# A change to a kernel

A Trainium2 kernel in Tile. Each change is traced through the code before it is run; then its result is given, and at the end why.

## The inputs

The reference program's inputs, by name, type and shape:

~~~text
L0_attn_x: float32 [4, 512, 1024]
L0_ffn_W_base: float32 [1024, 1024]
L0_ffn_b_base: float32 [1024]
L0_ffn_W_gate: float32 [8, 1024]
L0_ffn_A: float32 [8, 16, 1024]
L0_ffn_B: float32 [8, 1024, 16]
L1_attn_wq_a: float32 [256, 1024]
L1_attn_q_a_ln_w: float32 [256]
L1_attn_wq_b: float32 [4096, 256]
L1_attn_wkv_a: float32 [128, 1024]
L1_attn_kv_a_ln_w: float32 [64]
L1_attn_wkv_b: float32 [6144, 64]
L1_attn_wo: float32 [1024, 4096]
L1_ffn_W: float32 [1024, 1024]
L1_ffn_b: float32 [1024]
L1_ffn_A: float32 [8, 16, 1024]
L1_ffn_B: float32 [8, 1024, 16]
L1_ffn_router_W: float32 [8, 1024]
L1_ffn_router_b: float32 [8]
~~~

## The kernel

This version passes the check below.

~~~python
import math
from contextlib import ExitStack
import concourse.bass as bass
import concourse.tile as tile
from concourse import mybir
from concourse.masks import make_causal_mask, make_identity
from concourse._compat import with_exitstack
F32 = mybir.dt.float32
FR = mybir.dt.float32r
AF = mybir.ActivationFunctionType
ALU = mybir.AluOpType
AX = mybir.AxisListType
PSUM = bass.MemoryType.PSUM
DRAM = bass.MemoryType.DRAM
P = 128
NB, S, D = 4, 512, 1024
NT = NB * S // P
TPB = S // P
ND = D // P
E, R = 8, 16
ER = E * R
H, NOPE, ROPE, VD, KVR, QR = 32, 64, 64, 128, 64, 256
HG = 8
NG = H // HG
HQ = 4
Q_START, Q_END = 34 + 144 + 1, S - 1
LORA_SCALE = 32 / 16
MSCALE = 0.1 * 1.0 * math.log(128.0) + 1.0
SM_SCALE = (NOPE + ROPE) ** (-0.5) * MSCALE * MSCALE
NEG = -1.0e30
GW = 32
NGR = D // GW
W0_COLS = ((0, 392), (392, 776), (776, 1160))
W1_COLS = ((0, 384), (384, 768), (768, 1152))
@with_exitstack
def block_kernel(ctx: ExitStack, tc: tile.TileContext, a: dict, out: bass.AP):
    nc = tc.nc
    V, A, G, T = nc.vector, nc.scalar, nc.gpsimd, nc.tensor
    const = ctx.enter_context(tc.tile_pool(name="const", bufs=1))
    small = ctx.enter_context(tc.tile_pool(name="small", bufs=3))
    dram = ctx.enter_context(tc.tile_pool(name="scratch", bufs=1, space=DRAM))
    xpool = tc.tile_pool(name="xres", bufs=1, side="right")
    xp = xpool.__enter__()
    x = xp.tile([P, NT, D], F32, name="x")
    x_in = a["x"].rearrange("(t p) d -> p t d", p=P)
    for j in range(TPB):
        for n in range(NB):
            t = n * TPB + j
            nc.sync.dma_start(out=x[:, t, :], in_=x_in[:, t, :])
    first = const.tile([P, 1], F32, name="first")
    V.memset(first, 1.0)
    A.activation(first, first, AF.Sqrt)
    ident = const.tile([P, P], F32, name="ident")
    make_identity(nc, ident)
    rank = const.tile([P, E], F32, name="rank")
    for e in range(E):
        G.memset(rank[:, e : e + 1], float(E - e))
    same_col = const.tile([P, GW], F32, name="same_col")
    V.tensor_copy(same_col, ident[:, 0:GW])
    for n in range(1, NB):
        V.tensor_tensor(same_col, same_col, ident[:, n * GW : (n + 1) * GW], ALU.add)
    same_n = const.tile([P, NB], F32, name="same_n")
    V.tensor_reduce(same_n, ident.rearrange("p (n l) -> p n l", n=NB), AX.X, ALU.add)
    def f32(t):
        return t.bitcast(F32)
    def rsqrt(v, n, eps, name="y2", bufs=3):
        ve = small.tile([P, n], F32, name="ve")
        V.tensor_scalar(ve, v, float(eps), None, ALU.add)
        root = small.tile([P, n], F32, name="root")
        A.activation(root, ve, AF.Sqrt)
        y = small.tile([P, n], F32, name="y")
        V.reciprocal(y, root)
        t = small.tile([P, n], F32, name="nt")
        V.tensor_tensor(t, y, y, ALU.mult)
        V.tensor_tensor(t, t, ve, ALU.mult)
        V.tensor_scalar(t, t, -0.5, 1.5, ALU.mult, ALU.add)
        y2 = small.tile([P, n], F32, name=name, bufs=bufs)
        V.tensor_tensor(y2, y, t, ALU.mult)
        return y2
    def statistics(xs, tag="", bufs=3, junk=()):
        n = len(xs)
        mv = small.tile([P, n, 2], F32, name=f"mv{tag}", bufs=bufs)
        for k, xt in enumerate(xs):
            if k < len(junk):
                nm = small.tile([P, 1], F32, name="nm")
                A.activation(junk[k], xt, AF.Identity, scale=-1.0 / D, accum_out=nm)
                sq = small.tile([P, 1], F32, name="sq")
                A.activation(junk[k], xt, AF.Square, bias=nm, accum_out=sq)
                V.tensor_scalar(mv[:, k, 0:1], nm, -1.0, None, ALU.mult)
                V.tensor_scalar(mv[:, k, 1:2], sq, 1.0 / D, None, ALU.mult)
                continue
            st = small.tile([P, 2, 6], F32, name="st")
            for c in range(2):
                V.bn_stats(st[:, c, :], xt[:, c * 512 : (c + 1) * 512])
            V.bn_aggr(mv[:, k, :], st)
        return mv, rsqrt(mv[:, :, 1], n, 1e-5, f"rstd{tag}", bufs)
    def normalise(dst, xt, mv, rstd, k):
        V.tensor_scalar(dst, xt, mv[:, k, 0:1], rstd[:, k : k + 1], ALU.subtract, ALU.mult)
    def split_psum(hi, lo, src):
        A.copy(hi, src)
        V.tensor_tensor(lo, src, f32(hi), ALU.subtract)
    def matmul3(ps, ah, al, bh, bl, start, stop, **kw):
        T.matmul(ps, lhsT=al, rhs=bh, start=start, stop=False, **kw)
        T.matmul(ps, lhsT=ah, rhs=bl, start=False, stop=False, **kw)
        T.matmul(ps, lhsT=ah, rhs=bh, start=False, stop=stop, **kw)
    def transposed(h, pools, ptp, sums=None):
        hp_, lp_ = pools
        hi = hp_.tile([P, ND, P], FR, name="hTh")
        lo = lp_.tile([P, ND, P], FR, name="hTl")
        for half in range(2):
            pt = ptp.tile([P, 4, P], F32, name="pt")
            for c in range(4):
                ch = half * 4 + c
                T.transpose(pt[:, c, :], h[:, ch * P : (ch + 1) * P], ident)
            part = slice(half * 4, half * 4 + 4)
            split_psum(hi[:, part, :], lo[:, part, :], pt)
            if sums is not None:
                dst, r0, r1 = sums
                V.tensor_reduce(dst[:, part, :], pt[:, :, r0:r1], AX.X, ALU.add)
        return hi, lo
    def broadcast_rows(pool, src, n, name):
        t = pool.tile([P, n], F32, name=name)
        nc.sync.dma_start(out=t, in_=src.partition_broadcast(P))
        return t
    def load_split(pool, stage, src, shape, name, eng=None):
        raw = stage.tile(shape, F32, name="stage")
        nc.sync.dma_start(out=raw, in_=src)
        hi = pool.tile(shape, FR, name=f"{name}_h")
        lo = pool.tile(shape, FR, name=f"{name}_l")
        A.copy(hi, raw)
        (eng or V).tensor_tensor(lo, raw, f32(hi), ALU.subtract)
        return hi, lo
    GA, GB = 20, 12
    NQA, NQ = GA // 4, NGR // 4
    wpools, aside = ExitStack(), ExitStack()
    with tc.tile_pool(name="a_hTB", bufs=1) as hTBp, tc.tile_pool(name="a_WB", bufs=GB // 4) as WBp, \
            tc.tile_pool(name="a_work", bufs=2) as wk:
        hTAp = aside.enter_context(tc.tile_pool(name="a_hTA", bufs=1))
        WAp = aside.enter_context(tc.tile_pool(name="a_WA", bufs=NQA))
        hTA = hTAp.tile([P, GA, S], F32, name="hTA")
        hTB = hTBp.tile([P, GB, S], F32, name="hTB")
        def hT(g):
            return hTA[:, g, :] if g < GA else hTB[:, g - GA, :]
        def weights(gram, eng):
            masked = wk.tile([P, 4 * NB, GW], F32, name="masked")
            V.tensor_tensor(masked, gram.rearrange("p g (n l) -> p (g n) l", n=NB),
                            same_col.unsqueeze(1).to_broadcast([P, 4 * NB, GW]), ALU.mult)
            sc = wk.tile([P, 4, NB], F32, name="sc")
            V.tensor_reduce(sc.rearrange("p g n -> p (g n)"), masked, AX.X, ALU.add)
            top = small.tile([P, 4, 1], F32, name="top")
            V.tensor_reduce(top, sc, AX.X, ALU.max)
            ex = wk.tile([P, 4, NB], F32, name="ex")
            V.tensor_tensor(ex, sc, top.to_broadcast([P, 4, NB]), ALU.subtract)
            A.activation(ex, ex, AF.Exp, scale=1.0 / math.sqrt(S))
            den = small.tile([P, 4, 1], F32, name="den")
            V.tensor_reduce(den, ex, AX.X, ALU.add)
            rden = small.tile([P, 4, 1], F32, name="rden")
            V.reciprocal(rden, den)
            pr = wk.tile([P, 4, NB], F32, name="pr")
            V.tensor_tensor(pr, ex, rden.to_broadcast([P, 4, NB]), ALU.mult)
            V.tensor_tensor(pr, pr, same_n.unsqueeze(1).to_broadcast([P, 4, NB]), ALU.add)
            wt = wk.tile([P, 4 * NB, GW], F32, name="wt", bufs=3)
            eng.tensor_tensor(
                wt, pr.rearrange("p g n -> p (g n)").unsqueeze(2).to_broadcast([P, 4 * NB, GW]),
                same_col.unsqueeze(1).to_broadcast([P, 4 * NB, GW]), ALU.mult)
            return wt.rearrange("p (g n) l -> p g (n l)", g=4)
        def turned(wt, ps, Wp):
            for g in range(4):
                T.transpose(ps[:, g, :], wt[:, g, :], ident)
            w = Wp.tile([P, 4, P], F32, name="w")
            A.copy(w, ps)
            return w
        xv = x.rearrange("p (n j) (g l) -> p j g n l", n=NB, l=GW)
        def mix(q, w, j, psp):
            ps = psp.tile([P, 4, P], F32, name="ps")
            for g in range(4):
                T.matmul(ps[:, g, :], lhsT=hT(4 * q + g)[:, j * P : (j + 1) * P], rhs=w[:, g, :],
                         start=True, stop=True)
            xs = xv[:, j, 4 * q : 4 * q + 4]
            V.tensor_tensor(xs, xs, ps.rearrange("p g (n l) -> p g n l", n=NB), ALU.add)
        psA, psB = ExitStack(), ExitStack()
        with tc.tile_pool(name="a_hB", bufs=1) as hBp, tc.tile_pool(name="a_hA", bufs=2) as hAp:
            gAp = psA.enter_context(tc.tile_pool(name="a_gA", bufs=1, space=PSUM))
            hB = [hBp.tile([P, GB, P], F32, name=f"hB{j}") for j in range(TPB)]
            junk = hBp.tile([P, D], F32, name="junk")
            gA = [gAp.tile([P, 4, P], F32, name=f"gA{q}") for q in range(NQA)]
            with tc.tile_pool(name="a_pt", bufs=NQ - NQA, space=PSUM, side="right") as ptp:
                for j in range(TPB):
                    hA = hAp.tile([P, GA, P], F32, name="hA")
                    xs = [x[:, n * TPB + j, :] for n in range(NB)]
                    mv, rstd = statistics(xs, junk=[junk] * (1 + j % 2))
                    for n in range(NB):
                        for dst, c0, c1 in ((hA, 0, GA * GW), (hB[j], GA * GW, D)):
                            normalise(dst.rearrange("p g (n l) -> p n g l", n=NB)[:, n],
                                      xs[n][:, c0:c1].rearrange("p (g l) -> p g l", l=GW),
                                      mv, rstd, n)
                    for q in range(NQ):
                        pt = ptp.tile([P, 4, P], F32, name="pt")
                        for g in range(4 * q, 4 * q + 4):
                            src = hA[:, g, :] if g < GA else hB[j][:, g - GA, :]
                            T.transpose(pt[:, g % 4, :], src, ident)
                        dst = hTA[:, 4 * q : 4 * q + 4] if q < NQA else hTB[:, 4 * q - GA : 4 * q - GA + 4]
                        A.copy(dst[:, :, j * P : (j + 1) * P], pt)
                    for g in range(GA):
                        T.matmul(gA[g // 4][:, g % 4, :], lhsT=hA[:, g, :], rhs=hA[:, g, :],
                                 start=(j == 0 and g % 4 == 0), stop=(j == TPB - 1),
                                 skip_group_check=True)
            gBp = psB.enter_context(tc.tile_pool(name="a_gB", bufs=1, space=PSUM, side="right"))
            gB = [gBp.tile([P, 4, P], F32, name=f"gB{q}") for q in range(NQ - NQA)]
            for q in range(NQ - NQA):
                for g in range(4):
                    for j in range(TPB):
                        T.matmul(gB[q][:, g, :], lhsT=hB[j][:, 4 * q + g, :],
                                 rhs=hB[j][:, 4 * q + g, :], start=(j == 0 and g == 0),
                                 stop=(j == TPB - 1), skip_group_check=True)
            ws = [turned(weights(g, (G, V)[q % 2]), g, WAp) for q, g in enumerate(gA)]
        w0p = wpools.enter_context(tc.tile_pool(name="b_wA", bufs=1, side="right"))
        w0 = []
        def load_w0(pool, chunks, bufs):
            with tc.tile_pool(name="b_st", bufs=bufs, side="right") as stage:
                for ch in chunks:
                    w0.append(load_split(pool, stage, a["w0"][ch], [P, W0_COLS[-1][1]], f"w0{ch}",
                                         G))
        load_w0(w0p, range(ND // 2), 2)
        psA.close()
        with tc.tile_pool(name="a_ps", bufs=4, space=PSUM) as psp:
            ws += [turned(weights(g, (V, G)[q % 2]), g, WBp) for q, g in enumerate(gB)]
            for q in range(NQA):
                for j in range(TPB):
                    mix(q, ws[q], j, psp)
            aside.close()
            w0q = wpools.enter_context(tc.tile_pool(name="b_wB", bufs=1, side="right"))
            load_w0(w0q, range(ND // 2, ND), 2)
            jp = psB.enter_context(tc.tile_pool(name="a_junk", bufs=1))
            junk = jp.tile([P, D], F32, name="junk")
            stats0 = {}
            for j in range(TPB):
                for q in range(NQA, NQ):
                    mix(q, ws[q], j, psp)
                if j == 0:
                    stats0[0] = statistics([x[:, n * TPB, :] for n in range(NB)], junk=[junk] * 2)
        psB.close()
    def base(hts, w, cols, pop, part):
        hh, hl = hts
        po = []
        for c0, c1 in cols[part]:
            ps = pop.tile([P, 512], F32, name="po")
            for ch in range(ND):
                wh, wl = w[ch]
                matmul3(ps[:, 0 : c1 - c0], hh[:, ch, :], hl[:, ch, :], wh[:, c0:c1],
                        wl[:, c0:c1], start=(ch == 0), stop=(ch == ND - 1))
            po.append(ps)
        return po
    def weigh(po, rw, ptp, wk):
        hw = wk.tile([P, E, R], F32, name="hw")
        V.tensor_tensor(hw, po[0][:, 0:ER].rearrange("p (e r) -> p e r", e=E),
                        rw.unsqueeze(2).to_broadcast([P, E, R]), ALU.mult)
        pt = ptp.tile([P, 4, P], F32, name="pt")
        T.transpose(pt[:, 0, :], hw.rearrange("p e r -> p (e r)"), ident)
        hwh = wk.tile([P, P], FR, name="hwh")
        hwl = wk.tile([P, P], FR, name="hwl")
        split_psum(hwh, hwl, pt[:, 0, :])
        return hwh, hwl
    def finish(xt, po, hw, cols, bt):
        at = 0
        first = cols[-1][1] - D
        for s, (c0, c1) in enumerate(cols):
            skip = first if s == 0 else 0
            n = c1 - c0 - skip
            matmul3(po[s][:, skip : c1 - c0], hw[0], hw[1], bt[0][:, at : at + n],
                    bt[1][:, at : at + n], start=False, stop=True, skip_group_check=True)
            V.tensor_tensor(xt[:, at : at + n], xt[:, at : at + n], po[s][:, skip : c1 - c0],
                            ALU.add)
            at += n
    FIRST, LAST = slice(0, 2), slice(2, 3)
    order = [n * TPB + j for j in range(TPB) for n in range(NB)]
    x_d = [[dram.tile([P, 512], F32, name=f"x_d{t}_{k}") for k in range(2)] for t in range(NT)]
    rawp = ctx.enter_context(tc.tile_pool(name="raw", bufs=1))
    NA = QR + KVR + ROPE
    NEARLY = 1
    wA = []
    def split_shared(pool, ch):
        r = rawA[:, ch * NA : (ch + 1) * NA]
        h, l = (pool.tile([P, NA], FR, name=f"wA{ch}{k}") for k in "hl")
        A.copy(h, r)
        V.tensor_tensor(l, r, f32(h), ALU.subtract)
        wA.append((h, l))
    attn = ExitStack()
    cc = attn.enter_context(tc.tile_pool(name="c_const", bufs=1))
    def raw():
        return rawp.tile([P, ND * NA], F32, name="raw")
    stats1 = {}
    with tc.tile_pool(name="b_w", bufs=1) as bwp, tc.tile_pool(name="b_hTh", bufs=2) as hTh, \
            tc.tile_pool(name="b_hTl", bufs=2) as hTl, tc.tile_pool(name="b_h", bufs=2) as hp, \
            tc.tile_pool(name="b_work", bufs=2) as wk, \
            tc.tile_pool(name="b_pt", bufs=2, space=PSUM) as ptp, \
            tc.tile_pool(name="b_po", bufs=6, space=PSUM) as pop:
        with tc.tile_pool(name="b_stB", bufs=1) as stage:
            b0h, b0l = load_split(bwp, stage, a["b0T"], [P, D], "b0", G)
        bias0 = broadcast_rows(bwp, a["b0"], D, "bias0")
        def route(lg):
            def best(values):
                m = small.tile([P, 1], F32, name="best")
                V.tensor_reduce(m, values, AX.X, ALU.max)
                eq = wk.tile([P, E], F32, name="eq")
                V.scalar_tensor_tensor(out=eq, in0=values, scalar=m, in1=rank,
                                       op0=ALU.is_equal, op1=ALU.mult)
                k = small.tile([P, 1], F32, name="key")
                V.tensor_reduce(k, eq, AX.X, ALU.max)
                one = wk.tile([P, E], F32, name="one")
                V.tensor_scalar(one, eq, k, None, ALU.is_equal)
                return m, one
            m1, one1 = best(lg)
            rest = wk.tile([P, E], F32, name="rest")
            V.scalar_tensor_tensor(out=rest, in0=one1, scalar=NEG, in1=lg, op0=ALU.mult, op1=ALU.add)
            m2, one2 = best(rest)
            e2 = small.tile([P, 1], F32, name="e2")
            V.tensor_tensor(e2, m2, m1, ALU.subtract)
            A.activation(e2, e2, AF.Exp)
            w1 = small.tile([P, 1], F32, name="w1")
            V.tensor_scalar(w1, e2, 1.0, None, ALU.add)
            V.reciprocal(w1, w1)
            w2 = small.tile([P, 1], F32, name="w2")
            V.tensor_tensor(w2, e2, w1, ALU.mult)
            rw = wk.tile([P, E], F32, name="rw")
            V.tensor_scalar(rw, one1, w1, None, ALU.mult)
            V.scalar_tensor_tensor(out=rw, in0=one2, scalar=w2, in1=rw, op0=ALU.mult, op1=ALU.add)
            return rw
        def routed(po):
            lg = wk.tile([P, E], F32, name="lg")
            V.tensor_copy(lg, po[0][:, ER : ER + E])
            return route(lg)
        def turn0(s):
            t = order[s]
            h = hp.tile([P, D], F32, name="h")
            normalise(h, x[:, t, :], *stats0[s // NB], s % NB)
            return transposed(h, (hTh, hTl), ptp)
        hts = {0: turn0(0), 1: turn0(1)}
        po = {0: base(hts[0], w0, W0_COLS, pop, slice(0, 3))}
        for s, t in enumerate(order):
            if s + 1 < NT:
                po[s + 1] = base(hts[s + 1], w0, W0_COLS, pop, FIRST)
            q, k = divmod(s, NB)
            hw = weigh(po[s], routed(po[s]), ptp, wk)
            if k == 1 and q + 1 < TPB:
                stats0[q + 1] = statistics([x[:, n * TPB + q + 1, :] for n in range(NB)])
            if s + 2 < NT:
                hts[s + 2] = turn0(s + 2)
            G.tensor_tensor(x[:, t, :], x[:, t, :], bias0, ALU.add)
            if s + 1 < NT:
                po[s + 1] += base(hts[s + 1], w0, W0_COLS, pop, LAST)
            finish(x[:, t, :], po.pop(s), hw, W0_COLS, (b0h, b0l))
            for k_ in range(2):
                nc.sync.dma_start(out=x_d[t][k_], in_=x[:, t, k_ * 512 : (k_ + 1) * 512])
            if k == NB - 1 and q < TPB - 1:
                stats1[q] = statistics([x[:, n * TPB + q, :] for n in range(NB)], "c", 4)
            if s == NT // 2:
                rawA = raw()
                for ch in range(ND):
                    nc.sync.dma_start(out=rawA[:, ch * NA : (ch + 1) * NA], in_=a["waT"][ch])
                for ch in range(NEARLY):
                    split_shared(cc, ch)
    wpools.close()
    q_d = [dram.tile([P, 2, 2, S], F32, name=f"q_d{b}") for b in range(NB)]
    kT_d = [dram.tile([P, 2, S], F32, name=f"kT_d{b}") for b in range(NB)]
    kF_d = [dram.tile([P, P], F32, name=f"kF_d{b}") for b in range(NB)]
    k_d = [dram.tile([P, TPB, 3 * KVR], F32, name=f"k_d{b}") for b in range(NB)]
    wqp = attn.enter_context(tc.tile_pool(name="c_wq", bufs=3))
    inp = attn.enter_context(tc.tile_pool(name="c_in", bufs=2))
    ropeT = cc.tile([P, 2, S], F32, name="ropeT")
    nc.sync.dma_start(out=ropeT[NOPE:P], in_=a["ropeT"])
    causal = cc.tile([P, S], F32, name="causal")
    G.memset(causal, 0.0)
    make_causal_mask(nc, causal[:, S - P : S], -NEG)
    def fetch_query(qd):
        hs = slice(qd * HQ, (qd + 1) * HQ)
        r = raw()
        n = HQ * ROPE
        pe = r[:, 0 : 2 * n].rearrange("p (c h d) -> p c h d", c=2, h=HQ)
        n += n
        wqn = r[:, n : n + HQ // 2 * QR].rearrange("p (h d) -> p h d", h=HQ // 2)
        n += HQ // 2 * QR
        wk_ = r[:, n : n + HQ * KVR].rearrange("p (h d) -> p h d", h=HQ // 2)
        G.memset(wk_, 0.0)
        for c in range(2):
            nc.sync.dma_start(out=pe[:, c], in_=a["wqpT"][:, c, hs, :])
        for k in range(2):
            rows = slice(k * NOPE, (k + 1) * NOPE)
            pair = slice(qd * HQ + k, (qd + 1) * HQ, 2)
            nc.sync.dma_start(out=wqn[rows], in_=a["wqn"][:, pair, :])
            nc.sync.dma_start(out=wk_[rows, :, k * KVR : (k + 1) * KVR], in_=a["wk"][:, pair, :])
        return pe, wqn, wk_
    def prepare_query(fetched, psp):
        pe, wqn, wk_ = fetched
        wh = wqp.tile([P, 2, HQ, P], FR, name="wqh")
        wl = wqp.tile([P, 2, HQ, P], FR, name="wql")
        A.copy(wh[:, :, :, NOPE:P], pe)
        G.tensor_tensor(wl[:, :, :, NOPE:P], pe, f32(wh[:, :, :, NOPE:P]), ALU.subtract)
        ps = psp.tile([P, 2, HQ, KVR], F32, name="po")
        for c in range(2):
            for i in range(0, HQ, 2):
                T.matmul(ps[:, c, i : i + 2, :], lhsT=wqn[:, i // 2, c * P : (c + 1) * P],
                         rhs=wk_[:, i // 2, :], start=True, stop=True)
        split_psum(wh[:, :, :, 0:NOPE], wl[:, :, :, 0:NOPE], ps)
        return wh, wl
    def load_batch(b):
        q = inp.tile([P, 2, 2, S], FR, name="qT")
        nc.sync.dma_start(out=f32(q), in_=q_d[b])
        kT = inp.tile([P, 2, S], FR, name="kT")
        nc.sync.dma_start(out=f32(kT), in_=kT_d[b])
        kF = inp.tile([P, P], F32, name="kF")
        nc.sync.dma_start(out=kF, in_=kF_d[b])
        k = inp.tile([P, TPB, 3 * KVR], FR, name="k")
        nc.sync.dma_start(out=f32(k), in_=k_d[b])
        return q, kT, kF, k
    with tc.tile_pool(name="c1_w", bufs=1, side="right") as wap, \
            tc.tile_pool(name="c1_hTh", bufs=2) as hTh, \
            tc.tile_pool(name="c1_hTl", bufs=2) as hTl, tc.tile_pool(name="c1_h", bufs=2) as hp, \
            tc.tile_pool(name="c1_work", bufs=2) as wk, \
            tc.tile_pool(name="c1_pt", bufs=2, space=PSUM) as ptp, \
            tc.tile_pool(name="c1_pq", bufs=3, space=PSUM) as pqp, \
            tc.tile_pool(name="c1_pn", bufs=2, space=PSUM) as pnp, \
            tc.tile_pool(name="c1_pw", bufs=1, space=PSUM) as pwp:
        for ch in range(NEARLY, ND):
            split_shared(wap, ch)
        qlnw = wap.tile([P, 2], F32, name="qlnw")
        nc.sync.dma_start(out=qlnw, in_=a["q_ln"].rearrange("(c p) -> p c", p=P))
        V.tensor_scalar(qlnw, qlnw, -SM_SCALE, None, ALU.mult)
        kvlnw = broadcast_rows(wap, a["kv_ln"], KVR, "kvlnw")
        ropeN = wap.tile([P, 2, TPB, ROPE], F32, name="ropeN")
        nc.sync.dma_start(out=ropeN, in_=a["ropeN"])
        def turn1(s):
            h = hp.tile([P, D], F32, name="h")
            normalise(h, x[:, order[s], :], *stats1[s // NB], s % NB)
            return transposed(h, (hTh, hTl), ptp)
        def project(s, hts):
            hh, hl = hts
            pq = pqp.tile([P, NA], F32, name="pq")
            for ch in range(ND):
                matmul3(pq, hh[:, ch, :], hl[:, ch, :], wA[ch][0], wA[ch][1],
                        start=(ch == 0), stop=(ch == ND - 1))
            j = s // NB
            ss = small.tile([P, 2], F32, name="ss")
            junk = wk.tile([P, QR], F32, name="junk")
            A.activation(junk, pq[:, 0:QR], AF.Square, scale=QR ** -0.5, accum_out=ss[:, 0:1])
            A.activation(junk[:, 0:KVR], pq[:, QR : QR + KVR], AF.Square, scale=KVR ** -0.5,
                         accum_out=ss[:, 1:2])
            rs = rsqrt(ss, 2, 1e-6)
            qn = wk.tile([P, QR], F32, name="qn")
            kf = wk.tile([P, P], F32, name="kf")
            A.mul(qn, pq[:, 0:QR], rs[:, 0:1])
            V.scalar_tensor_tensor(out=kf[:, 0:KVR], in0=pq[:, QR : QR + KVR],
                                   scalar=rs[:, 1:2], in1=kvlnw, op0=ALU.mult, op1=ALU.mult)
            pe = QR + KVR
            half = ROPE // 2
            t1 = wk.tile([P, ROPE], F32, name="kt1")
            V.tensor_tensor(t1, pq[:, pe : pe + ROPE], ropeN[:, 0, j, :], ALU.mult)
            t2 = wk.tile([P, ROPE], F32, name="kt2")
            V.tensor_tensor(t2[:, 0:half], pq[:, pe + half : pe + ROPE],
                            ropeN[:, 1, j, 0:half], ALU.mult)
            V.tensor_tensor(t2[:, half:ROPE], pq[:, pe : pe + half],
                            ropeN[:, 1, j, half:ROPE], ALU.mult)
            V.tensor_tensor(kf[:, KVR:P], t1, t2, ALU.add)
            return qn, kf
        def keep(s, qk):
            qn, kf = qk
            b, j = order[s] // TPB, s // NB
            at = slice(j * P, (j + 1) * P)
            kc = wk.tile([P, 3 * KVR], FR, name="kc")
            A.copy(kc[:, 0:KVR], kf[:, 0:KVR])
            A.copy(kc[:, 2 * KVR :], kf[:, 0:KVR])
            V.tensor_tensor(kc[:, KVR : 2 * KVR], kf[:, 0:KVR], f32(kc[:, 0:KVR]), ALU.subtract)
            nc.sync.dma_start(out=k_d[b][:, j, :], in_=f32(kc))
            pn = pnp.tile([P, 3, P], F32, name="pn")
            for c in range(2):
                T.transpose(pn[:, c, :], qn[:, c * P : (c + 1) * P], ident)
            T.transpose(pn[:, 2, :], kf, ident)
            qT = wk.tile([P, 2, 2, P], FR, name="qT")
            for c in range(2):
                w = qlnw[:, c : c + 1]
                A.mul(qT[:, 0, c, :], pn[:, c, :], w)
                V.scalar_tensor_tensor(out=qT[:, 1, c, :], in0=pn[:, c, :], scalar=w,
                                       in1=f32(qT[:, 0, c, :]), op0=ALU.mult, op1=ALU.subtract)
            nc.sync.dma_start(out=q_d[b][:, :, :, at], in_=f32(qT))
            kT = wk.tile([P, 2, P], FR, name="kT")
            split_psum(kT[:, 0, :], kT[:, 1, :], pn[:, 2, :])
            nc.sync.dma_start(out=kT_d[b][:, :, at], in_=f32(kT))
            if j == 0:
                kF = wk.tile([P, P], F32, name="kF")
                A.copy(kF, pn[:, 2, :])
                nc.sync.dma_start(out=kF_d[b], in_=kF)
        hts, qk = {0: turn1(0), 1: turn1(1)}, {}
        stats1[TPB - 1] = statistics([x[:, t, :] for t in order[-NB:]], "c", 4)
        wqs, batches = {}, {}
        for s in range(NT + 1):
            if s < NT:
                qk[s] = project(s, hts[s])
            if s + 2 < NT:
                hts[s + 2] = turn1(s + 2)
            if s > 0:
                keep(s - 1, qk[s - 1])
                if order[s - 1] == TPB - 1:
                    batches[0, 0] = load_batch(0)
            if s in (6, 10):
                wq_raw = fetch_query(s // 4 - 1)
            if s in (8, 12):
                wqs[s // 4 - 2] = prepare_query(wq_raw, pwp)
    xpool.__exit__(None, None, None)
    W1N = W1_COLS[-1][1]
    w1 = []
    def fetch_w1(ch):
        r = raw()[:, 0 : 2 * W1N].rearrange("p (c n) -> p c n", c=2)
        for k in range(2):
            nc.sync.dma_start(out=r[:, k], in_=a["w1"][ch + k])
        return r
    def prepare_w1(r, pool):
        for k in range(2):
            h, l = (pool.tile([P, W1N], FR, name=f"w1{len(w1)}{q}") for q in "hl")
            A.copy(h, r[:, k])
            (V if k else G).tensor_tensor(l, r[:, k], f32(h), ALU.subtract)
            w1.append((h, l))
    w1p = ctx.enter_context(tc.tile_pool(name="d_wA", bufs=1, side="right"))
    with ExitStack() as c2:
        wup = c2.enter_context(tc.tile_pool(name="c2_wout", bufs=HG // 2, side="right"))
        cxp = c2.enter_context(tc.tile_pool(name="c2_cx", bufs=2, side="right"))
        xsp = c2.enter_context(tc.tile_pool(name="c2_x", bufs=3, side="right"))
        pso = c2.enter_context(tc.tile_pool(name="c2_pso", bufs=2, space=PSUM, side="right"))
        heads = c2.enter_context(ExitStack())
        qp = heads.enter_context(tc.tile_pool(name="c2_q", bufs=2))
        tp = heads.enter_context(tc.tile_pool(name="c2_t", bufs=1))
        pp = heads.enter_context(tc.tile_pool(name="c2_p", bufs=2))
        wop = heads.enter_context(tc.tile_pool(name="c2_wo", bufs=2))
        psq = heads.enter_context(tc.tile_pool(name="c2_psq", bufs=1, space=PSUM))
        pss = heads.enter_context(tc.tile_pool(name="c2_pss", bufs=2, space=PSUM))
        pst = heads.enter_context(tc.tile_pool(name="c2_pst", bufs=2, space=PSUM))
        psv = heads.enter_context(tc.tile_pool(name="c2_psv", bufs=1, space=PSUM))
        lo_, hi_, mid = slice(NOPE, NOPE + 32), slice(NOPE + 32, P), slice(NOPE, P)
        AT = {0: 0, 3: S + P, 1: S + 2 * P, 2: S + 5 * P}
        TW = S + 7 * P
        pTh = tp.tile([P, TW], FR, name="pTh")
        pTl = tp.tile([P, TW], FR, name="pTl")
        V.memset(f32(pTh[:, S : S + P]), 0.0)
        V.memset(f32(pTl[:, S : S + P]), 0.0)
        OF = {3: 0, 2: 512, 1: 896, 0: 1152}
        units = [(g, b, i) for g in range(NG) for b in range(NB) for i in range(HG)]
        NU = len(units)
        queries, probs, contexts, wouts = {}, {}, {}, {}
        def query(u):
            g, b, i = units[u]
            wh, wl = wqs[2 * g + i // HQ]
            q = batches[g, b][0]
            ps = psq.tile([P, S], F32, name="psq")
            for c in range(2):
                matmul3(ps, wh[:, c, i % HQ, :], wl[:, c, i % HQ, :], q[:, 0, c, :], q[:, 1, c, :],
                        start=(c == 0), stop=(c == 1))
            queries[u] = ps
        def rotate_query(u):
            ps = queries[u]
            f = qp.tile([P, S], F32, name="qf")
            A.copy(f, ps)
            t1 = qp.tile([P, S], F32, name="t1", bufs=1)
            t2 = qp.tile([P, S], F32, name="t2", bufs=1)
            V.tensor_tensor(t2[lo_], ps[hi_], ropeT[hi_, 1, :], ALU.mult)
            V.tensor_tensor(t2[hi_], ps[lo_], ropeT[lo_, 1, :], ALU.mult)
            G.tensor_tensor(t1[mid], f[mid], ropeT[mid, 0, :], ALU.mult)
            G.tensor_tensor(f[mid], t1[mid], t2[mid], ALU.add)
            queries[u] = f
        def split_query(u):
            f = queries[u]
            h = qp.tile([P, S - P], FR, name="qh")
            l = qp.tile([P, S - P], FR, name="ql")
            V.tensor_copy(h, f[:, P:S])
            G.tensor_tensor(l, f[:, P:S], f32(h), ALU.subtract)
            queries[u] = f, h, l
        def scores(u):
            g, b, i_ = units[u]
            f, h, l = queries.pop(u)
            _, kT, kF, _ = batches[g, b]
            p = pp.tile([P, 1280], F32, name="p")
            mn = small.tile([P, TPB], F32, name="mn")
            rs = small.tile([P, TPB], F32, name="rs")
            for i in range(TPB - 1, -1, -1):
                n = (i + 1) * P
                ps = pss.tile([P, S], F32, name="pss")
                if i == 0:
                    T.matmul(ps[:, 0:n], lhsT=f[:, 0:P], rhs=kF, start=True, stop=True)
                else:
                    at = slice((i - 1) * P, i * P)
                    matmul3(ps[:, 0:n], h[:, at], l[:, at], kT[:, 0, 0:n], kT[:, 1, 0:n],
                            start=True, stop=True)
                to = p[:, OF[i] : OF[i] + n]
                V.tensor_tensor_reduce(out=to, in0=ps[:, 0:n], in1=causal[:, S - n : S], scale=1.0,
                                       scalar=-NEG, op0=ALU.add, op1=ALU.min,
                                       accum_out=mn[:, i : i + 1])
                A.activation(to, to, AF.Exp, bias=mn[:, i : i + 1], scale=-1.0,
                             accum_out=rs[:, i : i + 1])
                if i > 0:
                    yield
            ri = small.tile([P, TPB], F32, name="ri")
            V.reciprocal(ri, rs)
            for i in range(TPB - 1, -1, -1):
                n = (i + 1) * P
                to = p[:, OF[i] : OF[i] + n]
                if i == 3:
                    V.tensor_scalar(to, to, ri[:, i : i + 1], None, ALU.mult)
                elif i == 2:
                    A.mul(to, to, ri[:, i : i + 1])
                else:
                    G.tensor_tensor(to, to, ri[:, i : i + 1].to_broadcast([P, n]), ALU.mult)
            probs[u] = p
            yield
        def turn(u):
            p = probs.pop(u)
            for at, js in ((0, (0,)), (S + P, (3, 1)), (S + 5 * P, (2,))):
                ps = pst.tile([P, S], F32, name="pst")
                w = 0
                for j in js:
                    for i in range(j, TPB):
                        T.transpose(ps[:, w : w + P], p[:, OF[i] + j * P : OF[i] + (j + 1) * P], ident)
                        w += P
                split_psum(pTh[:, at : at + w], pTl[:, at : at + w], ps[:, 0:w])
                yield
        def context(u):
            g, b, i = units[u]
            k = batches[g, b][3]
            if i == 0:
                contexts[g, b] = cxp.tile([P, HG // 2, S], F32, name="cx")
            dst = contexts[g, b][:, i // 2, :]
            ps = psv.tile([P, S], F32, name="psv")
            odd = i % 2
            for n, (j, pT) in enumerate((j, pT) for j in range(TPB) for pT in (pTl, pTh)):
                w = S - j * P
                at, w = (S, 2 * P) if j == TPB - 1 else (AT[j], w)
                T.matmul(ps[:, S - w : S], lhsT=k[:, j, odd * KVR : odd * KVR + P],
                         rhs=pT[:, at : at + w], start=(n == 0), stop=(n == 2 * TPB - 1))
            own = slice(odd * KVR, (odd + 1) * KVR)
            other = slice((1 - odd) * KVR, (2 - odd) * KVR)
            low = tp.tile([P, S], F32, name="low")
            A.copy(low[own], ps[other])
            V.tensor_tensor(dst[own], ps[own], low[own], ALU.add)
        def project(g, b):
            cx = contexts.pop((g, b))
            for j in range(TPB):
                h = cxp.tile([P, HG // 2, P], FR, name="cxh")
                l = cxp.tile([P, HG // 2, P], FR, name="cxl")
                src = cx[:, :, j * P : (j + 1) * P]
                A.copy(h, src)
                G.tensor_tensor(l, src, f32(h), ALU.subtract)
                for half in range(2):
                    xd = x_d[b * TPB + j][half]
                    xs = xsp.tile([P, 512], F32, name="xs")
                    nc.sync.dma_start(out=xs, in_=xd)
                    cols = slice(half * 512, half * 512 + 512)
                    po = pso.tile([P, 512], F32, name="po")
                    for pr, (wh, wl) in enumerate(wouts[g]):
                        matmul3(po, h[:, pr, :], l[:, pr, :], wh[:, cols], wl[:, cols],
                                start=(pr == 0), stop=(pr == HG // 2 - 1))
                        if pr in (1, 2):
                            yield
                    V.tensor_tensor(xs, xs, po, ALU.add)
                    nc.sync.dma_start(out=xd, in_=xs)
                    yield
        def fetch_output(g, pr):
            wo = [wop.tile([VD, D], F32, name="wo") for k in range(2)]
            for k in range(2):
                nc.sync.dma_start(out=wo[k], in_=a["woT"][g * HG + 2 * pr + k])
            wv = wop.tile([VD, 2, KVR], F32, name="wv")
            nc.sync.dma_start(out=wv, in_=a["wv"][:, g * HG + 2 * pr : g * HG + 2 * pr + 2, :])
            return wo, wv
        def prepare_output(g, fetched):
            wouts[g] = []
            for pr in range(HG // 2):
                wo, wv = fetched
                wh = wup.tile([P, D], FR, name="woh")
                wl = wup.tile([P, D], FR, name="wol")
                for half in range(2):
                    cols = slice(half * 512, half * 512 + 512)
                    po = pso.tile([P, 512], F32, name="po")
                    for k in range(2):
                        T.matmul(po[k * KVR : (k + 1) * KVR, :], lhsT=wv[:, k, :],
                                 rhs=wo[k][:, cols], start=True, stop=True)
                    split_psum(wh[:, cols], wl[:, cols], po)
                    yield
                wouts[g].append((wh, wl))
                if pr + 1 < HG // 2:
                    fetched = fetch_output(g, pr + 1)
                yield
        def advance(gen, n=1):
            for _ in range(n):
                if gen is not None:
                    next(gen, None)
        for u in range(2):
            query(u)
            rotate_query(u)
        split_query(0)
        filler, per = None, 1
        for u in range(NU + 2):
            B, i = divmod(u - 2, HG)
            g, b = divmod(B, NB)
            if i == 0 and B > 0:
                filler, per = project(*divmod(B - 1, NB)), 1 + (b == 0)
            if i == HG // 2 and b == 0 and g < NG:
                filler, per = prepare_output(g, wo_raw), 1
            sc = scores(u) if u < NU else iter(())
            tn = turn(u - 1) if 0 < u <= NU else iter(())
            advance(sc)
            advance(sc)
            if 0 <= u - 2 < NU:
                context(u - 2)
            advance(filler, per)
            advance(sc)
            if u + 1 < NU:
                split_query(u + 1)
            advance(sc)
            advance(tn)
            advance(tn)
            advance(filler, per)
            if u < NU:
                g, b, i = units[u]
                if (b, i) in ((1, 4), (NB - 1, HQ)) and g + 1 < NG:
                    wqs[2 * g + 2 + b // 2] = prepare_query(wq_raw, pso)
            if u + 2 < NU:
                query(u + 2)
            advance(tn)
            if u + 2 < NU:
                rotate_query(u + 2)
            advance(filler, per)
            if u < NU:
                g, b, i = units[u]
                if i == 2 and u + HG < NU:
                    nx = units[u + HG]
                    batches[nx[:2]] = load_batch(nx[1])
                if b == 0 and i == 0:
                    wo_raw = fetch_output(g, 0)
                if b in (1, 3) and i == 0 and g + 1 < NG:
                    wq_raw = fetch_query(2 * g + 2 + b // 2)
                if (g, b, i) == (NG - 1, 1, 0):
                    w1_raw = fetch_w1(0)
                if (g, b, i) == (NG - 1, 1, 3):
                    prepare_w1(w1_raw, w1p)
        heads.close()
        attn.close()
        advance(filler, 3)
        filler = project(NG - 1, NB - 1)
        advance(filler, 3)
        dp = ctx.enter_context(ExitStack())
        w1q = dp.enter_context(tc.tile_pool(name="d_wB", bufs=1))
        hTh = dp.enter_context(tc.tile_pool(name="d_hTh", bufs=4))
        hTl = dp.enter_context(tc.tile_pool(name="d_hTl", bufs=4))
        hp = dp.enter_context(tc.tile_pool(name="d_h", bufs=1))
        xtp = dp.enter_context(tc.tile_pool(name="d_x", bufs=2 * TPB))
        wk = dp.enter_context(tc.tile_pool(name="d_work", bufs=2))
        ptp = dp.enter_context(tc.tile_pool(name="d_pt", bufs=2, space=PSUM))
        def fetch(b):
            xs = []
            for j in range(TPB):
                xt = xtp.tile([P, D], F32, name="xt")
                for k in range(2):
                    nc.sync.dma_start(out=xt[:, k * 512 : (k + 1) * 512], in_=x_d[b * TPB + j][k])
                xs.append(xt)
            return xs, statistics(xs)
        xs, stats, hts, sums, rw, po = {}, {}, {}, {}, {}, {}
        def turn1(s):
            b, j = divmod(s, TPB)
            h = hp.tile([P, D], F32, name="h")
            normalise(h, xs[b][j], *stats[b], j)
            r0, r1 = max(Q_START - j * P, 0), min(Q_END - j * P, P)
            if r0 < r1:
                sums[j] = small.tile([P, ND, 1], F32, name=f"sum{j}")
            hts[s] = transposed(h, (hTh, hTl), ptp, (sums[j], r0, r1) if r0 < r1 else None)
        xs[0], stats[0] = fetch(0)
        turn1(0)
        for ch in (2, 4):
            w1_raw = fetch_w1(ch)
            advance(filler, 6)
            prepare_w1(w1_raw, w1q)
            turn1(ch // 2)
        advance(filler, 3 * 2 * TPB)
    w1r = dp.enter_context(tc.tile_pool(name="d_wC", bufs=1, side="right"))
    pop = dp.enter_context(tc.tile_pool(name="d_po", bufs=6, space=PSUM))
    prepare_w1(fetch_w1(6), w1r)
    rwT = w1r.tile([P, E, ND], F32, name="rwT")
    nc.sync.dma_start(out=rwT, in_=a["rwT"])
    rb = broadcast_rows(w1r, a["rb"], E, "rb")
    ones = w1r.tile([P, P], F32, name="ones")
    G.memset(ones, 1.0)
    bias1 = broadcast_rows(w1r, a["b1"], D, "bias1")
    b1_raw = raw()[:, 0:D]
    nc.sync.dma_start(out=b1_raw, in_=a["b1T"])
    bt1 = [w1r.tile([P, D], FR, name=f"b1{k}") for k in "hl"]
    A.copy(bt1[0], b1_raw)
    G.tensor_tensor(bt1[1], b1_raw, f32(bt1[0]), ALU.subtract)
    def mixture(sums):
        s = small.tile([P, ND, 1], F32, name="s")
        V.tensor_tensor(s, sums[1], sums[2], ALU.add)
        V.tensor_tensor(s, s, sums[3], ALU.add)
        V.tensor_scalar(s, s, 1.0 / (Q_END - Q_START), None, ALU.mult)
        part = wk.tile([P, E, ND], F32, name="part")
        V.tensor_tensor(part, rwT, s.rearrange("p c o -> p o c").to_broadcast([P, E, ND]), ALU.mult)
        each = small.tile([P, E], F32, name="each")
        V.tensor_reduce(each, part, AX.X, ALU.add)
        pr = ptp.tile([P, 4, P], F32, name="pt")
        T.matmul(pr[:, 0, 0:E], lhsT=ones, rhs=each, start=True, stop=True)
        lg = small.tile([P, E], F32, name="lg1")
        V.tensor_tensor(lg, pr[:, 0, 0:E], rb, ALU.add)
        nmx = small.tile([P, 1], F32, name="nmx1")
        V.tensor_reduce(nmx, lg, AX.X, ALU.max, negate=True)
        ex = small.tile([P, E], F32, name="ex1")
        den = small.tile([P, 1], F32, name="den1")
        A.activation(ex, lg, AF.Exp, bias=nmx, accum_out=den)
        rden = small.tile([P, 1], F32, name="rden1")
        V.reciprocal(rden, den)
        rw = wk.tile([P, E], F32, name="rw1")
        V.tensor_scalar(rw, ex, rden, LORA_SCALE, ALU.mult, ALU.mult)
        return rw
    out_v = out.rearrange("(t p) d -> p t d", p=P)
    for s in range(NT + 1):
        b, j = divmod(s, TPB)
        if s < NT:
            po[s] = base(hts[s], w1, W1_COLS, pop, FIRST)
            G.tensor_tensor(xs[b][j], xs[b][j], bias1, ALU.add)
        if s > 0:
            hw = weigh(po[s - 1], rw[(s - 1) // TPB], ptp, wk)
        if j == 0 and b + 1 < NB:
            xs[b + 1], stats[b + 1] = fetch(b + 1)
        if s + 3 < NT:
            turn1(s + 3)
        if s < NT and j == 0:
            rw[b] = mixture(sums)
        if s < NT:
            po[s] += base(hts.pop(s), w1, W1_COLS, pop, LAST)
        if s > 0:
            pb, pj = divmod(s - 1, TPB)
            finish(xs[pb][pj], po.pop(s - 1), hw, W1_COLS, bt1)
            nc.sync.dma_start(out=out_v[:, s - 1, :], in_=xs[pb][pj])
def _cos_sin(seq_len, dim=ROPE, base=10000.0, factor=128.0, beta_fast=32.0, beta_slow=1.0,
             orig_max=2048):
    import numpy as np
    def corr_dim(r):
        return dim * math.log(orig_max / (r * 2 * math.pi)) / (2 * math.log(base))
    low = max(math.floor(corr_dim(beta_fast)), 0)
    high = min(math.ceil(corr_dim(beta_slow)), dim - 1)
    hi = high + 0.001 if low == high else float(high)
    ramp = np.clip((np.arange(dim // 2, dtype=np.float32) - low) / (hi - low), 0.0, 1.0)
    keep = 1.0 - ramp
    extra = 1.0 / base ** (np.arange(0, dim, 2, dtype=np.float32) / dim)
    inter = extra / factor
    inv_freq = inter * (1.0 - keep) + extra * keep
    freqs = np.outer(np.arange(seq_len, dtype=np.float32), inv_freq)
    emb = np.concatenate([freqs, freqs], axis=-1)
    return np.cos(emb).astype(np.float32), np.sin(emb).astype(np.float32)
def _laid_out(i):
    import numpy as np
    even_odd = np.concatenate([np.arange(0, ROPE, 2), np.arange(1, ROPE, 2)])
    half = ROPE // 2
    cos, sin = _cos_sin(S)
    by_tile = lambda t: t.reshape(TPB, P, ROPE).transpose(1, 0, 2)
    signed = np.concatenate([-sin[:, :half], sin[:, half:]], axis=1)
    signed_T = np.concatenate([sin[:, :half], -sin[:, half:]], axis=1)
    wkv_a = i["L1_attn_wkv_a"]
    wq_b = i["L1_attn_wq_b"].reshape(H, NOPE + ROPE, QR)
    wkv_b = i["L1_attn_wkv_b"].reshape(H, NOPE + VD, KVR)
    chunks = lambda w: w.T.reshape(ND, P, -1)
    lora_in = lambda w: w.reshape(ER, D)
    lora_out = lambda w: w.transpose(0, 2, 1).reshape(ER, D)
    return {
        "x": i["L0_attn_x"].reshape(NB * S, D),
        "w0": chunks(np.concatenate([lora_in(i["L0_ffn_A"]), i["L0_ffn_W_gate"], i["L0_ffn_W_base"]])),
        "b0T": lora_out(i["L0_ffn_B"]),
        "b0": i["L0_ffn_b_base"],
        "waT": chunks(np.concatenate([i["L1_attn_wq_a"], wkv_a[:KVR], wkv_a[KVR:][even_odd]])),
        "q_ln": i["L1_attn_q_a_ln_w"],
        "kv_ln": i["L1_attn_kv_a_ln_w"],
        "wqn": wq_b[:, :NOPE].transpose(1, 0, 2),
        "wqpT": wq_b[:, NOPE:][:, even_odd].transpose(2, 0, 1).reshape(2, P, H, ROPE).transpose(1, 0, 2, 3),
        "wk": wkv_b[:, :NOPE].transpose(1, 0, 2),
        "wv": wkv_b[:, NOPE:].transpose(1, 0, 2),
        "woT": i["L1_attn_wo"].T.reshape(H, VD, D),
        "w1": chunks(np.concatenate([lora_in(i["L1_ffn_A"]), i["L1_ffn_W"]])),
        "b1T": lora_out(i["L1_ffn_B"]),
        "b1": i["L1_ffn_b"],
        "rwT": i["L1_ffn_router_W"].reshape(E, ND, P).transpose(2, 0, 1),
        "rb": i["L1_ffn_router_b"],
        "ropeN": np.stack([by_tile(cos), by_tile(signed)], axis=1),
        "ropeT": np.stack([cos.T, signed_T.T], axis=1),
    }
def kernel(**inputs):
    import numpy as _np
    import concourse.bacc as _bacc
    import concourse.tile as _tile
    from concourse.bass_utils import run_bass_kernel_spmd as _run
    nc = _bacc.Bacc("TRN2", target_bir_lowering=False, num_devices=1)
    arrays, args = {}, {}
    for name, v in _laid_out({k: _np.asarray(v) for k, v in inputs.items()}).items():
        v = _np.ascontiguousarray(v)
        arrays[f"in_{name}_dram"] = v
        args[name] = nc.dram_tensor(f"in_{name}_dram", v.shape, mybir.dt.from_np(v.dtype), kind="ExternalInput").ap()
    out = nc.dram_tensor("out_0_dram", (NB * S, D), F32, kind="ExternalOutput").ap()
    with _tile.TileContext(nc) as tc:
        block_kernel(tc, args, out)
    r = _run(nc, [arrays], core_ids=[0])
    return r.results[0]["out_0_dram"].reshape(NB, S, D)
~~~

## The check

Each version is built for the chip and then run in the instruction-level simulator with its race detector on. The run must end, and the outputs must be finite and agree with the reference within bounds. A version can fail by a data race, a semaphore race, a deadlock, NaN or inf, wrong values, a read of memory that it has not written, or a refusal by the build. The simulator fills memory that was never written with NaN and refuses most reads of bytes that still belong to an earlier tile. Tile gives a tile its slot at its first write; tiles of one tag take their slots in the order in which the code first writes them, while other ready work may be reordered; a deadlock over slots is found when the kernel is built. The race detector takes semaphore waits and drains, with what follows from them, as order. Queue order serves between TensorE's matmuls and transposes, except in the row-tile case below; on another engine it does not order a compute instruction's write after an earlier compute instruction's read, whatever the distance. It also counts as data races, when nothing orders them, two engines on one PSUM bank and 32-partition quadrant, reads included; two matmuls from different row tiles of one tiling mode into one bank and quadrant; and two Pool instructions in which different Q7 cores both read or both write the same 16 partitions, the cores being counted from each operand's start partition. A wait on an engine's compute instruction covers its earlier compute instructions. Most reads of SBUF or PSUM bytes last written under another tensor's name are refused, padding included.

## Change 1, to the kernel above

~~~diff
--- before.py
+++ after.py
@@ -896,7 +896,7 @@
         arrays[f"in_{name}_dram"] = v
         args[name] = nc.dram_tensor(f"in_{name}_dram", v.shape, mybir.dt.from_np(v.dtype), kind="ExternalInput").ap()
     out = nc.dram_tensor("out_0_dram", (NB * S, D), F32, kind="ExternalOutput").ap()
-    with _tile.TileContext(nc) as tc:
+    with _tile.TileContext(nc, linearize=True) as tc:
         block_kernel(tc, args, out)
     r = _run(nc, [arrays], core_ids=[0])
     return r.results[0]["out_0_dram"].reshape(NB, S, D)
~~~

### Trace

1. One hunk: `_tile.TileContext(nc)` becomes `_tile.TileContext(nc, linearize=True)`. No instruction, shape, index, pool, tag or `bufs` changes. It touches the issue order, the moments at which slots are handed out, and the generated semaphore waits.

2. The body of `TileContext` is left out, and the Trainium skill does not say what `linearize` does. By its name it issues instructions in written order. The code can answer one question: does written order ever first-write a tile whose slot is freed only by a reader written later on the same queue? That would be a slot deadlock at build.

3. First feed-forward loop, tag `po` in `b_po`, 6 slots. `base(hts[0], ..., slice(0, 3))` takes 3. At s=0, FIRST takes 2 (5 held) and LAST takes 1 (6 held); `finish(..., po.pop(s), ...)` frees 3. s=7 repeats 3, 5, 6, 3. s=15 allocates nothing. The peak is 6 of 6.

4. `hTh`, 2 slots: `hts[0]` is last read by the `base` before the loop, so `turn0(2)` at s=0 finds it free. At s=1, `turn0(3)` takes the slot of `hts[1]`, whose LAST was written at s=0.

5. Untagged statistics, `mv` and `rstd`, 3 slots. `stats0[1]` is written at s=1 and read by `turn0(4..7)` at s=2..5; `stats0[2]` is written at s=5. At most two are live. Tag "c" has 4 slots for `stats1[0..3]`, exactly four.

6. `raw`, 1 slot. `rawA` is written at s=8 and last read by `split_shared(wap, 7)`. `fetch_query` at s=6 and 10 is read by `prepare_query` at 8 and 12. In attention, the fetch at (b=1, i=0) is read at (1,4), and the one at (3,0) at (3,4). `fetch_w1(0)` at (3,1,0) is read at (3,1,3). Every read precedes the next fetch.

7. `wqh`, 3 slots. `wqs[2]` at u=12 takes the third. `wqs[3]` at u=28 needs the slot of `wqs[0]`, last read by `query(27)` at u=25. At u=44, `wqs[4]` needs that of `wqs[1]`, last read by `query(31)` at u=29.

8. `c_in`, 2 slots. At u=2, batch 1 takes the second. At u=10, batch 2 needs batch 0, last read by `context(7)` at u=9. The margin is one trip and the sign is right.

9. `qf`, 2 slots, `psq` 1. Units 0 and 1 fill both `qf` slots. At trip u, `rotate_query(u + 2)` comes after the fourth `advance(sc)`, which writes `lhsT=f[:, 0:P]`, the last reader of unit u. `psq` is read out by `rotate_query` before the next `query`. `p` (2 slots): `turn(u - 1)` runs all three steps in trip u, ahead of `scores(u + 1)`.

10. Fillers. `project` yields 4 × 2 × 3 = 24 times, and 8 trips × 3 advances give 24. For b == 0, g > 0, `per` is 2, so 4 trips × 3 × 2 = 24 finish it before `prepare_output` replaces it at `i == HG // 2`. All reads of the old `woh` (4 slots) therefore precede the new writes. `prepare_output` yields 4 × 3 = 12, matching 4 trips × 3. `cx` (2 slots): the context of B+1 arrives after the projection of B−1 has ended.

11. Do `prepare_query(wq_raw, pso)` and a half-finished `project` collide on `po`, 2 slots? At u=12, B=1 and i=2: six advances came before, so the call follows advance 8, in the middle of the third group. One slot is held, the second is taken and freed by `split_psum`. One slot remains for it on every such trip.

12. Tail. The filler of B=15 starts at u=122. The loop ends at u=129, B=15, i=7, so `project(3, 2)` has its 24 advances. `project(3, 3)` gets 3 + 6 + 6 + 24.

13. Last loop. `hTh` has 4 slots: three are filled before it, and `turn1(s + 3)` takes the fourth at s=0. At s=1, `turn1(4)` reuses that of `hts[0]`, popped at s=0. `po`: s=1 holds 3 + 2 + 1 = 6, then `finish` frees 3. `xt`, 8 slots: `fetch(2)` at s=4 needs the slots of `xs[0]`, and `xs[0][3]` is read by `finish` and the store later in the same trip.

14. Follow that. The fourth load, into the `xt` slot of `xs[0][3]`, stands on `nc.sync` ahead of `dma_start(out=out_v[:, 3, :], in_=xs[0][3])`. At that point `xs[0][3]`, `xs[1][0..3]` and three new tiles hold 1 + 4 + 3 = 8 slots. The ninth tile waits for a release that needs the store, and in written order the store sits behind it on the same queue. `statistics(xs)` on VectorE likewise precedes the adds of `finish`.

15. Weighing: steps 3 to 12 close on counts. Step 14 does not: the passing version relies on the scheduler moving `finish` and the store ahead of that load. With written order enforced the cycle is certain. The forecast is a slot deadlock found at build; the doubt lies in the unseen option's meaning.

Verdict before the run: it deadlocks (chance of passing: 10 in 100).

### Result

The version deadlocked.

~~~text
DeadlockException: Deadlock detected!
Tile xt_19510 (needed by I-19511, InstDMACopy from kernel.py::759) is waiting for a slot of tag 'xt' (without tag= or offset=, a tile's tag is its name) of pool 'd_x' (bufs=8); all of that tag's slots are held by xt_18652, xt_18983, xt_18986, xt_18989, xt_18992, xt_19501, xt_19504, xt_19507.
If the tiles on a line above must be live at the same time, raise bufs= for their tag or give some of them another tag.
  line 899, in kernel: with _tile.TileContext(nc, linearize=True) as tc:
~~~

## Trying a fix

Step 14 found it: `xt_19510`, the ninth `xt` of `d_x` (`bufs=8`), waits behind the eight named holders for `xs[0][3]`, whose `finish` and store are written later. The repair here puts `fetch(b + 1)` after that store; more slots would cost SBUF.

~~~diff
--- before.py
+++ after.py
@@ -822,6 +822,4 @@
         if s > 0:
             hw = weigh(po[s - 1], rw[(s - 1) // TPB], ptp, wk)
-        if j == 0 and b + 1 < NB:
-            xs[b + 1], stats[b + 1] = fetch(b + 1)
         if s + 3 < NT:
             turn1(s + 3)
@@ -834,4 +832,6 @@
             finish(xs[pb][pj], po.pop(s - 1), hw, W1_COLS, bt1)
             nc.sync.dma_start(out=out_v[:, s - 1, :], in_=xs[pb][pj])
+        if j == 0 and b + 1 < NB:
+            xs[b + 1], stats[b + 1] = fetch(b + 1)
 def _cos_sin(seq_len, dim=ROPE, base=10000.0, factor=128.0, beta_fast=32.0, beta_slow=1.0,
              orig_max=2048):
~~~

At s=4, 8 and 12 the fetch now follows the last store of the previous batch, so four current tiles and four new ones fill the 8 slots. The first reader of the new batch, `turn1(s + 3)`, comes one trip later. At s=0 the fetch fills the four free slots. No tile or space is added. The counts for `po`, `hTh`, `mv` and `rw1` stay within their slots; what remains is the unseen behaviour of `linearize` in the run. Chance of passing: 88 in 100.

The patched version passed the check.

The pass confirms that moving `fetch(b + 1)` behind the store removes the slot cycle and that no further deadlock was hidden; the patched version was not run on a chip. It cures the fault and keeps `linearize=True`. It gives up the earlier place of the next batch's loads and statistics. Moving `finish` and its store ahead of the fetch is another, untested place. The forecast's "At s=4, 8 and 12" is false: `b + 1 < NB` allows no fetch at s=12. Its "first reader of the new batch" is false too: `statistics(xs)` inside `fetch` reads the new tiles before `turn1(s + 3)` does.

## Why change 1 failed

The rule comes from the check: a tile gets its slot at its first write, so a first write whose free slot depends on an access issued behind it can never start. The lines stood in the same order in the kernel above, which passed. There Tile was free to reorder ready work, so the releasing `finish` and store could go ahead of the fourth load. What `linearize=True` does is not printed; the result fits issue in written order. The build stops here.

On a chip. The build stops while the instructions are being ordered, so no program exists and nothing reaches a chip.

The trace in hindsight. Step 14 decided it: "1 + 4 + 3 = 8 slots", with the ninth tile behind a release written later.

Step 2 rested on a guess from the name of `linearize`, since the body of `TileContext` is left out, and step 15 carried that guess as its doubt. The result settles it as far as this loop goes: the store was not moved ahead of the load. The message names only tag 'xt', and the patched version passed with every `bufs` unchanged; both agree with the counts of steps 3 to 12.

To carry over. When a change takes away the scheduler's freedom to reorder, count each tag's live tiles in written order at every first write, prefetches above all. In that order, a count above `bufs`, with the releasing access written later on the same queue, is a slot deadlock at build.
